# A change to a kernel

A Trainium2 kernel in Tile for eight cores. Each change is traced through the code before it is run; then its result is given, and at the end why.

## The inputs

From the reference program:

~~~python
kernel_name = 'mk_early_fusion_d1_tok_img1024_r4_79979d'
~~~

The reference program's inputs, by name, type and shape, before any split over the cores:

~~~text
x: bfloat16 [16, 3, 96, 96]
txt: bfloat16 [16, 77, 256]
L0_tok_W: bfloat16 [768, 256]
L0_tok_b: bfloat16 [256]
L0_tok_cls_token: bfloat16 [1, 1, 256]
L0_tok_pos_embedding: bfloat16 [1, 37, 256]
L0_tok_gamma: bfloat16 [256]
L0_tok_beta: bfloat16 [256]
L0_attn_W_dq: bfloat16 [128, 256]
L0_attn_W_uq: bfloat16 [256, 128]
L0_attn_W_dkv: bfloat16 [128, 256]
L0_attn_W_uk: bfloat16 [256, 128]
L0_attn_W_uv: bfloat16 [256, 128]
L0_attn_W_o: bfloat16 [256, 256]
L0_ffn_w_gate: bfloat16 [1024, 256]
L0_ffn_w_up: bfloat16 [1024, 256]
L0_ffn_w_down: bfloat16 [256, 1024]
~~~

## The kernel

This version passes the check below.

~~~python
from contextlib import ExitStack
import ml_dtypes
import numpy as np
import concourse.bass as bass
import concourse.tile as tile
from concourse import mybir
F32 = mybir.dt.float32
BF = mybir.dt.bfloat16
HF = mybir.dt.float16
ALU = mybir.AluOpType
ACT = mybir.ActivationFunctionType
AX = mybir.AxisListType
T = 114
E = 256
NH = 16
MAGIC = 1536.0
GROUPS = [list(range(8))]
CORE8 = ("core_a", "core_b", "hbm")
def input_shard_spec():
    return {
        "x": (CORE8, None, None, None),
        "txt": (CORE8, None, None),
        "L0_ffn_w_gate": (CORE8, None),
        "L0_ffn_w_up": (CORE8, None),
        "L0_ffn_w_down": (None, CORE8),
    }
NC_ = 128 + 5 * T
def _positions():
    p0 = np.arange(T)
    p1 = p0.copy()
    p1[:64] = np.arange(64) + 37
    p1[64:101] = np.arange(37)
    return p0, p1
def _consts():
    c = np.zeros((128, NC_), np.float32)
    c[:, :128] = np.eye(128)
    for b, pos in enumerate(_positions()):
        ok = pos[None, :] <= pos[:, None]
        m = np.where(ok, 0.0, -1e30)
        o = 128 + T + 2 * T * b
        c[:T, o : o + T] = m
        c[:T, o + T : o + 2 * T] = m.T
    o = 128
    for i in range(36):
        for r in (1 + i, 65 + i):
            c[i + 1, o + r] = 1
            c[37, o + r] = 1
    for r in (0, 64):
        c[0, o + r] = 1
        c[38, o + r] = 1
    return c.astype(ml_dtypes.bfloat16)
def kernel(tc, ins, outs):
    nc = tc.nc
    out = outs[0]
    W = ins["L0_tok_W"]
    cst_dram = nc.inline_tensor(_consts(), name="cst")
    ET = mybir.EngineType
    with (
        ExitStack() as stack,
        tc.sbuf_pool(name="sb", bufs=1) as sb,
        tc.psum_pool(name="pa", bufs=1) as pa,
    ):
        S = [pa.tile([128, 512], F32, name="S%d" % i) for i in range(4)]
        Q = [pa.tile([128, 512], F32, name="Q%d" % i) for i in range(2)]
        G = [pa.tile([128, 512], F32, name="G%d" % i) for i in range(2)]
        def st_(shape, dt, name):
            return sb.tile(shape, dt, name=name)
        def mm(out, lhsT, rhs, start=True, stop=True):
            nc.tensor.matmul(out, lhsT, rhs, start=start, stop=stop, skip_group_check=True)
        manual = stack.enter_context(ExitStack())
        manual.enter_context(tc.manual_schedule(engines={ET.PE, ET.Activation, ET.DVE, ET.Pool}))
        warm = st_([128, 512], BF, "warm")
        nc.vector.memset(warm[:], 0.0)
        xr = st_([72, 768], BF, "xr")
        nc.sync.dma_start(out=xr[:], in_=ins["x"].rearrange("b c (r p) w -> (b c r) (p w)", p=8))
        cst = st_([128, NC_], BF, "cst")
        nc.scalar.dma_start(out=cst[:, 0 : 128 + T], in_=cst_dram[:, 0 : 128 + T])
        wt = st_([128, 6, E], BF, "wt")
        Wv = W.rearrange("(n q) e -> q n e", q=128)
        nc.sync.dma_start(out=wt[:, 0:3, :], in_=Wv[:, 0:3, :])
        nc.sync.dma_start(out=wt[:, 3:6, :], in_=Wv[:, 3:6, :])
        pbc = st_([39, E], BF, "pbc")
        nc.scalar.dma_start(out=pbc[0:37, :], in_=ins["L0_tok_pos_embedding"][0, :, :])
        nc.gpsimd.dma_start(out=pbc[37:38, :], in_=ins["L0_tok_b"][:].unsqueeze(0))
        nc.gpsimd.dma_start(out=pbc[38:39, :], in_=ins["L0_tok_cls_token"][0, :, :])
        gam = st_([T, E], BF, "gam")
        nc.gpsimd.dma_start(out=gam[:], in_=ins["L0_tok_gamma"][:].partition_broadcast(T))
        tx = st_([T, 2, E], BF, "tx")
        beta = ins["L0_tok_beta"][:]
        txt = ins["txt"]
        fw = st_([128, 3, E], BF, "fw")
        nc.gpsimd.dma_start(out=tx[0:37, 0, :], in_=beta.partition_broadcast(37))
        nc.gpsimd.dma_start(out=fw[:, 0, :], in_=ins["L0_ffn_w_gate"][:, :])
        nc.gpsimd.dma_start(out=tx[64:101, 1, :], in_=beta.partition_broadcast(37))
        nc.gpsimd.dma_start(out=fw[:, 1, :], in_=ins["L0_ffn_w_up"][:, :])
        nc.gpsimd.dma_start(
            out=fw[:, 2, :].rearrange("p (a i) -> p a i", a=2),
            in_=ins["L0_ffn_w_down"].rearrange("(a p) i -> p a i", p=128),
        )
        wuq = st_([128, 2, 128], BF, "wuq")
        nc.sync.dma_start(out=wuq[:], in_=ins["L0_attn_W_uq"].rearrange("(a p) l -> p a l", p=128))
        wdq = st_([128, E], BF, "wdq")
        nc.sync.dma_start(out=wdq[:], in_=ins["L0_attn_W_dq"][:, :])
        nc.scalar.dma_start(out=tx[37:T, 0, :], in_=txt[0, :, :])
        nc.scalar.dma_start(out=tx[0:64, 1, :], in_=txt[1, 0:64, :])
        nc.sync.dma_start(out=tx[101:T, 1, :], in_=txt[1, 64:77, :])
        wuk = st_([128, 2, 128], BF, "wuk")
        nc.sync.dma_start(out=wuk[:], in_=ins["L0_attn_W_uk"].rearrange("(a p) l -> p a l", p=128))
        wdkv = st_([128, E], BF, "wdkv")
        nc.sync.dma_start(out=wdkv[:], in_=ins["L0_attn_W_dkv"][:, :])
        wo = st_([128, 2, E], BF, "wo")
        nc.sync.dma_start(out=wo[:], in_=ins["L0_attn_W_o"].rearrange("(a p) j -> p a j", p=128))
        nc.sync.dma_start(out=cst[:, 128 + T :], in_=cst_dram[:, 128 + T :])
        wuv = st_([128, 2, 128], BF, "wuv")
        nc.gpsimd.dma_start(out=wuv[:], in_=ins["L0_attn_W_uv"].rearrange("(a p) l -> p a l", p=128))
        nc.scalar.preload_act_table_set("natural_log_exp_and_others")
        ident = cst[:, 0:128]
        sel = cst[0:39, 128 : 128 + T]
        o = 128 + T
        maskq = [cst[0:T, o + 2 * T * b : o + 2 * T * b + T] for b in range(2)]
        maskt = [cst[0:T, o + 2 * T * b + T : o + 2 * T * b + 2 * T] for b in range(2)]
        eps = st_([128, 1], F32, "eps")
        nc.vector.memset(eps[:], 1e-5)
        neghalf = st_([128, 1], F32, "neghalf")
        nc.vector.memset(neghalf[:], -0.5)
        onesf = st_([128, 128], F32, "onesf")
        nc.vector.memset(onesf[:], 1.0)
        mq = st_([128, 2, NH, 32], HF, "mq")
        mk = st_([128, 2, NH, 32], HF, "mk")
        xT = st_([128, 12, 37], BF, "xT")
        nc.vector.memset(xT[:, :, 0:1], 0.0)
        nc.vector.memset(mq[:], 0.0)
        nc.vector.memset(mk[:], 0.0)
        negm = [st_([T, NH, 32], BF, "negm%d" % b) for b in range(2)]
        va = [st_([T, NH, 17], HF, "va%d" % b) for b in range(2)]
        for b in range(2):
            nc.vector.memset(negm[b][:], 0.0)
            nc.vector.memset(va[b][:, :, 16:17], 1.0)
        tall = st_([128, 8, 3], F32, "tall")
        wall = [st_([128, 8, E], BF, "wall%d" % t) for t in range(3)]
        oall = [st_([T, 8, n], BF, "oall%d" % i) for i, n in enumerate((E, E))]
        cc = stack.enter_context(
            tc.collective(replica_groups=GROUPS, shared_outs=[t[:] for t in (tall, *wall, *oall)], sems=6)
        )
        fill = Q[0]
        def fillers(n, cols=512):
            for _ in range(n):
                mm(fill[:, 0:cols], warm[:, 0:128], warm[:, 0:cols])
        fillers(5)
        xr2 = st_([72, 6, 8, 16], BF, "xr2")
        nc.vector.tensor_copy(out=xr2[:], in_=xr[:].rearrange("q (p v s) -> q v p s", p=8, v=6))
        for v in range(6):
            mm(
                S[v // 3][:, 72 * (v % 3) : 72 * (v % 3) + 72], xr2[:, v].rearrange("q p s -> q (p s)"),
                ident[0:72, 0:72].rearrange("p (r h) -> p h r", h=2),
            )
        fillers(1)
        for k in range(2):
            nc.vector.tensor_copy(
                out=xT[:, :, 1:].rearrange("p q (r v) -> p q r v", v=6)[:, :, :, 3 * k : 3 * k + 3],
                in_=S[k][:, 0:216].rearrange("p (v q r) -> p q r v", v=3, r=6),
            )
        mm(S[2][0:T, 0:E], sel, pbc[:], True, False)
        for n in range(6):
            c, hf = n // 2, n % 2
            for b in range(2):
                mm(
                    S[2][64 * b : 64 * b + 37, 0:E], xT[:, 6 * hf + 3 * b + c, :],
                    wt[:, n, :], False, n == 5,
                )
        bsel = st_([T, 2], F32, "bsel")
        for b in range(2):
            nc.vector.tensor_reduce(
                out=bsel[:, b : b + 1], in_=ident[0:T, 64 * b : 64 * b + 37], axis=AX.X, op=ALU.add
            )
        nc.vector.tensor_scalar(
            out=bsel[:], in0=bsel[:], scalar1=1e4, scalar2=1e4, op0=ALU.mult, op1=ALU.subtract
        )
        kone = st_([128, 1], F32, "kone")
        nc.vector.tensor_reduce(
            out=kone[:], in_=ident.rearrange("p (i r) -> p i r", r=32)[:, :, 16:17], axis=AX.XY, op=ALU.add
        )
        identh = st_([128, 128], HF, "identh")
        nc.vector.tensor_copy(out=identh[:], in_=ident)
        part = st_([128, 3], F32, "part")
        def absum(i):
            nc.vector.tensor_reduce(
                out=part[:, i : i + 1], in_=fw[:, i, :], axis=AX.X, op=ALU.add, apply_absolute_value=True
            )
        absum(0)
        wuqT = st_([128, E], BF, "wuqT")
        pu_ = G[0]
        for a in range(2):
            mm(pu_[:, 128 * a : 128 * a + 128], wuq[:, a, :], ident)
        nc.scalar.copy(out=wuqT[:], in_=pu_[:, 0:E])
        fillers(1)
        pB = G[1]
        mqT = st_([128, 2, E], HF, "mqT")
        for jb in range(2):
            mm(pB[:, 256 * jb : 256 * jb + 256], wuqT[:, 128 * jb : 128 * jb + 128], wdq[:])
        pA = G[0]
        for cb in range(2):
            mm(pA[:, 256 * cb : 256 * cb + 256], wdq[:, 128 * cb : 128 * cb + 128], wuqT[:])
        wT = st_([128, 3, E], BF, "wT")
        pfw = Q[1]
        def fw_t(i):
            for a in range(2):
                mm(
                    pfw[:, 256 * (i % 2) + 128 * a : 256 * (i % 2) + 128 * a + 128],
                    fw[:, i, 128 * a : 128 * a + 128], ident,
                )
        fillers(1)
        fw_t(0)
        fw_t(1)
        fillers(1)
        h = st_([T, 2, E], F32, "h")
        st0 = st_([T, 6], F32, "st0")
        nc.vector.bn_stats(out=st0[:], in_=S[2][0:T, 0:E])
        mv0 = st_([T, 2], F32, "mv0")
        nc.vector.bn_aggr(out=mv0[:], in_=st0[:])
        t0 = st_([T, E], F32, "t0")
        nc.vector.scalar_tensor_tensor(
            out=t0[:], in0=S[2][0:T, 0:E], scalar=mv0[:, 0:1], in1=gam[:], op0=ALU.subtract, op1=ALU.mult
        )
        rb = st_([T, 2], F32, "rb")
        ln0 = st_([T, 1], F32, "ln0")
        nc.scalar.activation(out=ln0[:], in_=mv0[:, 1:2], func=ACT.Ln, bias=eps[0:T, :])
        def rstd0(b):
            nc.scalar.activation(
                out=rb[:, b : b + 1], in_=ln0[:], func=ACT.Exp, scale=-0.5, bias=bsel[:, b : b + 1]
            )
        rstd0(0)
        nc.scalar.copy(out=mqT[:].rearrange("p k e -> p (k e)"), in_=pB[:])
        rstd0(1)
        x1 = [st_([T, E], HF, "x1%d" % b) for b in range(2)]
        m1 = [st_([T, 2], F32, "m1%d" % b) for b in range(2)]
        s1 = [st_([T, 6], F32, "s1%d" % b) for b in range(2)]
        r1, ln1 = [None, None], [None, None]
        x1T = [st_([128, 2, T], HF, "x1T%d" % b) for b in range(2)]
        def blend(b):
            nc.vector.scalar_tensor_tensor(
                out=h[:, b, :], in0=t0[:], scalar=rb[:, b : b + 1], in1=tx[:, b, :], op0=ALU.mult, op1=ALU.add
            )
        def stats(b):
            nc.vector.bn_stats(out=s1[b][:], in_=h[:, b, :])
            nc.vector.bn_aggr(out=m1[b][:], in_=s1[b][:])
        def rstd1(b):
            ln1[b] = st_([T, 1], F32, "ln1%d" % b)
            r1[b] = st_([T, 1], F32, "r1%d" % b)
            nc.scalar.activation(out=ln1[b][:], in_=m1[b][:, 1:2], func=ACT.Ln, bias=eps[0:T, :])
        def rstd1_exp(b):
            nc.scalar.activation(out=r1[b][:], in_=ln1[b][:], func=ACT.Exp, scale=-0.5)
        def normed(b):
            nc.vector.tensor_scalar(
                out=x1[b][:], in0=h[:, b, :], scalar1=m1[b][:, 0:1], scalar2=r1[b][:], op0=ALU.subtract, op1=ALU.mult
            )
        def x1t(b):
            px = (S[0], G[1])[b]
            for a in range(2):
                mm(px[:, a * T : a * T + T], x1[b][:, 128 * a : 128 * a + 128], identh[0:T, 0:T])
            return px
        def x1_evac(b, px):
            eng = (nc.vector.tensor_copy, nc.scalar.copy)[b]
            eng(out=x1T[b][:].rearrange("p a t -> p (a t)"), in_=px[:, 0 : 2 * T])
        woT = st_([128, 2, E], BF, "woT")
        keffT = st_([128, E], HF, "keffT")
        for kc in range(2):
            for a in range(2):
                mm(
                    S[0][:, 256 * kc + 128 * a : 256 * kc + 128 * a + 128],
                    wo[:, a, 128 * kc : 128 * kc + 128], ident,
                )
        for jb in range(2):
            mm(S[3][:, 0:E], wuk[:, jb, :], mqT[:, jb, :], jb == 0, jb == 1)
        nc.scalar.copy(out=woT[:].rearrange("p k e -> p (k e)"), in_=S[0][:])
        blend(0)
        stats(0)
        rstd1(0)
        rstd1_exp(0)
        nc.scalar.copy(out=keffT[:], in_=S[3][:, 0:E])
        nc.scalar.mul(out=mq[:, :, :, 0:16], in_=pA[:].rearrange("p (k h d) -> p k h d", k=2, d=16), mul=0.25)
        absum(1)
        absum(2)
        def mask(i, m):
            mask_bank(S[i], m)
        def mask_bank(bank, m):
            mm(bank[0:T, 0 : 4 * T], ident[0:T, 0:T], m.unsqueeze(1).to_broadcast([T, 4, T]), True, False)
        mask(1, maskq[0])
        veff = st_([128, E], HF, "veff")
        mv = st_([128, 2, E], HF, "mv")
        for jb in range(2):
            mm(Q[0][:, 0:E], wuv[:, jb, :], woT[:, jb, :], jb == 0, jb == 1)
        normed(0)
        px0 = x1t(0)
        nc.scalar.copy(out=veff[:], in_=Q[0][:, 0:E])
        pD = G[1]
        for cb in range(2):
            mm(pD[:, 256 * cb : 256 * cb + 256], wdkv[:, 128 * cb : 128 * cb + 128], keffT[:])
        mm(S[3][:, 0:3], onesf[:], part[:])
        tot = st_([128, 3], F32, "tot")
        nc.scalar.copy(out=tot[:], in_=S[3][:, 0:3])
        inc = cc.remote_dma_broadcast_einops(tall[:], tot[:], remote_sem=cc.sems[0], repeat="R p f -> S p R f")
        cc.wait_inc(cc.sems[0], inc, acquire=[tall[:]])
        nc.scalar.copy(out=mk[:, :, :, 0:16], in_=pD[:].rearrange("p (k h d) -> p k h d", k=2, d=16))
        for cb in range(2):
            mm(S[2][:, 256 * cb : 256 * cb + 256], wdkv[:, 128 * cb : 128 * cb + 128], veff[:])
        blend(1)
        x1_evac(0, px0)
        qT = [st_([128, 4 * T], HF, "qT%d" % b) for b in range(2)]
        q2 = [st_([128, 4 * T], HF, "q2%d" % b) for b in range(2)]
        kT = [st_([128, 4 * T], HF, "kT%d" % b) for b in range(2)]
        pq, pk = Q, G
        def project(b, m, p):
            for c in range(4):
                for kc in range(2):
                    mm(
                        p[:, c * T : c * T + T], m[:, kc, 4 * c : 4 * c + 4, :].rearrange("p h d -> p (h d)"),
                        x1T[b][:, kc, :], c == 0 and kc == 0, kc == 1,
                    )
        def q_evac(b):
            nc.scalar.copy(out=qT[b][:], in_=pq[b][:, 0 : 4 * T])
        def k_evac(b):
            o, i = kT[b][:], pk[b][:, 0 : 4 * T]
            if b == 0:
                nc.vector.tensor_scalar(out=o, in0=i, scalar1=kone[:], scalar2=None, op0=ALU.add)
            else:
                nc.scalar.activation(out=o, in_=i, func=ACT.Identity, bias=kone[:])
        def vv(b):
            for kc in range(2):
                mm(G[0][0:T, 0:E], x1T[b][:, kc, :], mv[:, kc, :], kc == 0, kc == 1)
        def va_evac(b):
            nc.scalar.copy(
                out=va[b][:, :, 0:16], in_=G[0][0:T, 0:E].rearrange("p (h d) -> p h d", d=16)
            )
        def scores(banks, lhs, rhs):
            for c in range(4):
                ct = slice(c * T, c * T + T)
                for i, bank in banks:
                    r = slice(32 * i, 32 * i + 32)
                    mm(bank[0:T, ct], lhs[r, ct], rhs[r, ct], False, c == 3)
        def row_max(b, i):
            nc.vector.tensor_reduce(
                out=negm[b][:].rearrange("p (c i) r -> p c i r", i=4)[:, :, i, 16],
                in_=S[i][0:T, 0 : 4 * T].rearrange("p (c k) -> p c k", c=4),
                axis=AX.X, op=ALU.max, negate=True,
            )
        def sub_max(b):
            for c in range(4):
                mm(
                    pq[b][:, c * T : c * T + T], negm[b][:, 4 * c : 4 * c + 4, :].rearrange("p h r -> p (h r)"),
                    ident[0:T, 0:T], False, True,
                )
            (nc.scalar.copy, nc.vector.tensor_copy)[b](out=q2[b][:], in_=pq[b][:, 0 : 4 * T])
        ex = [st_([T, 4, 4 * T], BF, "ex%d" % b) for b in range(2)]
        py = G
        def expo(b, i, bank):
            nc.scalar.activation(out=ex[b][:, i, :], in_=bank[0:T, 0 : 4 * T], func=ACT.Exp)
        def pvmm(b, ii):
            for i in ii:
                for c in range(4):
                    hh = 4 * c + i
                    mm(py[b][0:T, 17 * hh : 17 * hh + 17], ex[b][:, i, c * T : c * T + T], va[b][:, hh, :])
        project(0, mq, pq[0])
        project(0, mk, pk[0])
        stats(1)
        rstd1(1)
        nc.vector.tensor_copy(out=wT[:, 0:2, :], in_=pfw[:].rearrange("p (i e) -> p i e", i=2))
        k_evac(0)
        nc.scalar.copy(out=mv[:].rearrange("p k e -> p (k e)"), in_=S[2][:])
        q_evac(0)
        rstd1_exp(1)
        mask(3, maskq[0])
        mask(0, maskq[0])
        mask(2, maskq[0])
        for a in range(2):
            mm(Q[1][:, 128 * a : 128 * a + 128], fw[:, 2, 128 * a : 128 * a + 128], ident)
        nc.scalar.copy(out=wT[:, 2, :], in_=Q[1][:, 0:E])
        wmean = st_([128, 3], F32, "wmean")
        nc.vector.tensor_reduce(out=wmean[:], in_=tall[:].rearrange("p r f -> p f r"), axis=AX.X, op=ALU.add)
        normed(1)
        nc.vector.tensor_scalar(
            out=wmean[:], in0=wmean[:], scalar1=1.0 / (1024 * 256), scalar2=1e-5, op0=ALU.mult, op1=ALU.max
        )
        scores([(i, S[i]) for i in range(4)], qT[0], kT[0])
        px1 = x1t(1)
        x1_evac(1, px1)
        vv(0)
        va_evac(0)
        row_max(0, 0)
        thr = st_([128, 2, 3], F32, "thr")
        for k in range(2):
            nc.vector.tensor_scalar(
                out=thr[:, k, :], in0=wmean[:], scalar1=0.5 - k, scalar2=None, op0=ALU.mult
            )
        for i in range(1, 4):
            row_max(0, i)
        sgn = st_([128, 2, 3, E], BF, "sgn")
        tern = [st_([128, E], BF, "tern%d" % t) for t in range(3)]
        def ternary(eng, i):
            for k in range(2):
                eng.tensor_scalar(
                    out=sgn[:, k, i, :], in0=wT[:, i, :], scalar1=thr[:, k, i : i + 1], scalar2=None,
                    op0=(ALU.is_gt, ALU.is_lt)[k],
                )
            eng.tensor_tensor(out=tern[i][:], in0=sgn[:, 0, i, :], in1=sgn[:, 1, i, :], op=ALU.subtract)
        def share(i):
            inc = cc.remote_dma_broadcast_einops(
                wall[i][:], tern[i][:], remote_sem=cc.sems[1 + i], repeat="R p f -> S p R f"
            )
            cc.wait_inc(cc.sems[1 + i], inc, acquire=[wall[i][:]])
        for i in range(3):
            ternary(nc.gpsimd, i)
            share(i)
        project(1, mq, pq[1])
        q_evac(1)
        project(1, mk, pk[1])
        k_evac(1)
        vv(1)
        va_evac(1)
        for i in (0, 1, 2):
            mask(i, maskq[1])
        scores([(i, S[i]) for i in (0, 1)], qT[1], kT[1])
        row_max(1, 0)
        row_max(1, 1)
        sub_max(0)
        mask(3, maskq[1])
        scores([(i, S[i]) for i in (2, 3)], qT[1], kT[1])
        row_max(1, 2)
        row_max(1, 3)
        mask_bank(S[0], maskt[0])
        mask_bank(Q[0], maskt[0])
        scores([(0, S[0]), (1, Q[0])], kT[0], q2[0])
        expo(0, 0, S[0])
        expo(0, 1, Q[0])
        mask_bank(S[1], maskt[0])
        mask_bank(S[2], maskt[0])
        scores([(2, S[1]), (3, S[2])], kT[0], q2[0])
        expo(0, 2, S[1])
        expo(0, 3, S[2])
        sub_max(1)
        pvmm(0, (0, 1))
        mask_bank(S[3], maskt[1])
        mask_bank(S[0], maskt[1])
        scores([(0, S[3]), (1, S[0])], kT[1], q2[1])
        expo(1, 0, S[3])
        expo(1, 1, S[0])
        mask_bank(Q[0], maskt[1])
        mask_bank(S[1], maskt[1])
        scores([(2, Q[0]), (3, S[1])], kT[1], q2[1])
        expo(1, 2, Q[0])
        expo(1, 3, S[1])
        pvmm(0, (2, 3))
        nc.scalar.preload_act_table(ACT.Silu)
        pvmm(1, range(4))
        h1 = [st_([T, E], F32, "h1%d" % b) for b in range(2)]
        obuf = st_([T, 2, E], BF, "obuf")
        xqT = [st_([128, 2, T], BF, "xqT%d" % b) for b in range(2)]
        sg = [st_([T, 3], F32, "sg%d" % b) for b in range(2)]
        sl = [st_([T, 2, 512], F32, "sl%d" % b) for b in range(2)]
        z = [st_([T, 2, 512], F32, "z%d" % b) for b in range(2)]
        zq = [st_([T, 2, 512], HF, "zq%d" % b) for b in range(2)]
        zT = [st_([128, 8, T], BF, "zT%d" % b) for b in range(2)]
        def small(n, name):
            return st_([T, n], F32, name)
        xqs = [None, None]
        pyv, rs, s2, m2, r2, d, am, qs, qr, sx, ama, rc, qz, sz, sd, pzs = ([None, None] for _ in range(16))
        def alloc(b):
            n = "%d" % b
            pyv[b] = py[b][0:T, 0 : 17 * NH].rearrange("p (h d) -> p h d", d=17)
            rs[b] = small(NH, "rs" + n)
            s2[b], m2[b] = small(6, "s2" + n), small(2, "m2" + n)
            for one, w, nm in (
                (r2, 1, "r2"), (am, 1, "am"), (qs, 1, "qs"), (qr, 1, "qr"), (sx, 1, "sx"), (ama, 2, "ama"),
                (rc, 2, "rc"), (qz, 1, "qz"), (sz, 1, "sz"), (sd, 1, "sd"), (d, E, "d"),
            ):
                one[b] = small(w, nm + n)
            xqs[b] = st_([T, E], HF, "xq" + n)
        def head_sum(b):
            nc.vector.reciprocal(out=rs[b][:], in_=pyv[b][:, :, 16])
        def head_norm(b):
            nc.vector.tensor_tensor(
                out=h1[b][:].rearrange("p (h d) -> p h d", d=16), in0=pyv[b][:, :, 0:16],
                in1=rs[b][:].unsqueeze(2).to_broadcast([T, NH, 16]), op=ALU.mult,
            )
        def resid2(b):
            nc.vector.tensor_add(out=h1[b][:], in0=h1[b][:], in1=h[:, b, :])
        def stats2(b):
            nc.vector.bn_stats(out=s2[b][:], in_=h1[b][:])
        def aggr2(b):
            nc.vector.bn_aggr(out=m2[b][:], in_=s2[b][:])
            nc.gpsimd.tensor_scalar(
                out=r2[b][:], in0=m2[b][:, 1:2], scalar1=1e-5, scalar2=1e-10, op0=ALU.add, op1=ALU.mult
            )
            nc.gpsimd.tensor_tensor(out=r2[b][:], in0=r2[b][:], in1=neghalf[0:T], op=ALU.pow)
        def center2(b):
            nc.vector.tensor_scalar(
                out=d[b][:], in0=h1[b][:], scalar1=m2[b][:, 0:1], scalar2=None, op0=ALU.subtract
            )
        def amax2(b):
            nc.vector.tensor_reduce(out=am[b][:], in_=d[b][:], axis=AX.X, op=ALU.max, apply_absolute_value=True)
        def quant2(b):
            nc.vector.reciprocal(out=qs[b][:], in_=am[b][:])
            nc.vector.tensor_scalar(
                out=qr[b][:], in0=qs[b][:], scalar1=r2[b][:], scalar2=127.0, op0=ALU.min, op1=ALU.mult
            )
            nc.vector.tensor_scalar(
                out=xqs[b][:], in0=d[b][:], scalar1=qr[b][:], scalar2=MAGIC, op0=ALU.mult, op1=ALU.add
            )
            nc.gpsimd.tensor_scalar(
                out=sx[b][:], in0=am[b][:], scalar1=r2[b][:], scalar2=1.0, op0=ALU.mult, op1=ALU.max
            )
            nc.gpsimd.tensor_scalar(
                out=sg[b][:], in0=wmean[0:T, :], scalar1=sx[b][:], scalar2=1e-5 / 127.0, op0=ALU.mult, op1=ALU.mult
            )
        pxq = [None, None]
        def xq_t(b):
            pxq[b] = G[b]
            for a in range(2):
                mm(pxq[b][:, a * T : a * T + T], xqs[b][:, 128 * a : 128 * a + 128], identh[0:T, 0:T])
        def xq_evac(b):
            nc.scalar.activation(
                out=xqT[b][:].rearrange("p a t -> p (a t)"), in_=pxq[b][:, 0 : 2 * T], func=ACT.Copy, bias=-MAGIC
            )
        def gate_up(b, hf):
            for t in range(2):
                for kc in range(2):
                    mm(
                        S[2 * hf + t][0:T, :], xqT[b][:, kc, :],
                        wall[t][:, 4 * hf : 4 * hf + 4, 128 * kc : 128 * kc + 128], kc == 0, kc == 1,
                    )
            nc.scalar.activation(
                out=sl[b][:, hf, :], in_=S[2 * hf][0:T, :], func=ACT.Silu, scale=sg[b][:, 0:1]
            )
        def zmul(b, hf):
            nc.vector.scalar_tensor_tensor(
                out=z[b][:, hf, :], in0=S[2 * hf + 1][0:T, :], scalar=sg[b][:, 1:2], in1=sl[b][:, hf, :],
                op0=ALU.mult, op1=ALU.mult,
            )
        def zmax(b, hf):
            nc.vector.tensor_reduce(
                out=ama[b][:, hf : hf + 1], in_=z[b][:, hf, :], axis=AX.X, op=ALU.max, apply_absolute_value=True
            )
        def zrec(b, hf):
            nc.vector.reciprocal(out=rc[b][:, hf : hf + 1], in_=ama[b][:, hf : hf + 1])
        def zclip(b):
            nc.vector.tensor_scalar(out=rc[b][:, 0:1], in0=rc[b][:, 0:1], scalar1=1e5, scalar2=None, op0=ALU.min)
        def zscale(b):
            nc.vector.tensor_scalar(
                out=qz[b][:], in0=rc[b][:, 1:2], scalar1=rc[b][:, 0:1], scalar2=127.0, op0=ALU.min, op1=ALU.mult
            )
            nc.gpsimd.tensor_scalar(
                out=sz[b][:], in0=ama[b][:, 1:2], scalar1=ama[b][:, 0:1], scalar2=1e-5, op0=ALU.max, op1=ALU.max
            )
            nc.gpsimd.tensor_scalar(
                out=sd[b][:], in0=sz[b][:], scalar1=wmean[0:T, 2:3], scalar2=1.0 / 127.0, op0=ALU.mult, op1=ALU.mult
            )
        def zquant(b):
            zv, zo = (t[b][:].rearrange("p h f -> p (h f)") for t in (z, zq))
            nc.vector.tensor_scalar(
                out=zo[:, 0:640], in0=zv[:, 0:640], scalar1=qz[b][:], scalar2=MAGIC, op0=ALU.mult, op1=ALU.add
            )
            nc.scalar.activation(
                out=zo[:, 640:1024], in_=zv[:, 640:1024], func=ACT.Copy, scale=qz[b][:], bias=MAGIC
            )
        def zq_t(b):
            pzs[b] = Q
            for hf in range(2):
                for a in range(4):
                    mm(pzs[b][hf][:, a * T : a * T + T], zq[b][:, hf, 128 * a : 128 * a + 128], identh[0:T, 0:T])
        def z_evac(b, hf):
            o = zT[b][:, 4 * hf : 4 * hf + 4, :].rearrange("p a t -> p (a t)")
            i = pzs[b][hf][:, 0 : 4 * T]
            if b == 1 and hf == 1:
                nc.vector.tensor_scalar(out=o, in0=i, scalar1=-MAGIC, scalar2=None, op0=ALU.add)
            else:
                nc.scalar.activation(out=o, in_=i, func=ACT.Copy, bias=-MAGIC)
        pd = [None, None]
        def down(b, cols=slice(0, E)):
            pd[b] = G[b if cols.start == 0 else 0]
            n = cols.stop - cols.start
            for a in range(8):
                mm(pd[b][0:T, 0:n], zT[b][:, a, :], wall[2][:, a, cols], a == 0, a == 7)
        def result(b, cols):
            nc.vector.scalar_tensor_tensor(
                out=obuf[:, b, cols], in0=pd[b][0:T, 0 : cols.stop - cols.start], scalar=sd[b][:],
                in1=h1[b][:, cols], op0=ALU.mult, op1=ALU.add,
            )
        def send(b, sem, cols):
            return cc.remote_dma_broadcast_einops(
                oall[b][:, :, cols], obuf[:, b, cols], remote_sem=sem, repeat="R p f -> S p R f"
            )
        def store(b):
            oo = out.rearrange("(r b) t e -> b t r e", b=2)[b]
            if b == 0:
                nc.sync.dma_start(out=oo, in_=oall[b][:])
            else:
                nc.sync.dma_start(out=oo[37:101], in_=oall[b][0:64])
                nc.scalar.dma_start(out=oo[0:37], in_=oall[b][64:101])
                nc.sync.dma_start(out=oo[101:T], in_=oall[b][101:T])
        def fillers2(n, bank):
            for _ in range(n):
                mm(bank[:], warm[:, 0:128], warm[:])
        alloc(0)
        alloc(1)
        head_sum(0)
        head_norm(0)
        resid2(0)
        stats2(0)
        head_sum(1)
        aggr2(0)
        center2(0)
        head_norm(1)
        amax2(0)
        resid2(1)
        quant2(0)
        fillers2(6, Q[1])
        xq_t(0)
        fillers2(2, Q[1])
        stats2(1)
        xq_evac(0)
        gate_up(0, 0)
        gate_up(0, 1)
        aggr2(1)
        center2(1)
        amax2(1)
        quant2(1)
        xq_t(1)
        xq_evac(1)
        zmul(0, 0)
        gate_up(1, 0)
        zmul(0, 1)
        gate_up(1, 1)
        zmax(0, 0)
        zrec(0, 0)
        zmax(0, 1)
        zclip(0)
        zrec(0, 1)
        zmul(1, 0)
        zscale(0)
        zquant(0)
        zmul(1, 1)
        fillers2(2, G[1])
        zq_t(0)
        z_evac(0, 0)
        z_evac(0, 1)
        zmax(1, 0)
        zrec(1, 0)
        zmax(1, 1)
        zclip(1)
        zrec(1, 1)
        down(0)
        zscale(1)
        zquant(1)
        result(0, slice(0, E))
        inc = send(0, cc.sems[4], slice(0, E))
        cc.wait_inc(cc.sems[4], inc, acquire=[oall[0][:]])
        store(0)
        zq_t(1)
        z_evac(1, 0)
        z_evac(1, 1)
        halves = [slice(0, 128), slice(128, 256)]
        inc = 0
        for cols in halves:
            down(1, cols)
            result(1, cols)
            inc += send(1, cc.sems[5], cols)
        cc.wait_inc(cc.sems[5], inc, acquire=[oall[1][:]])
        store(1)
~~~

## The check

Each version is built for the chip and then run in the instruction-level simulator with its race detector on. The run must end, and the outputs must be finite and agree with the reference within bounds. A version can fail by a data race, a semaphore race, a deadlock, NaN or inf, wrong values, a read of memory that it has not written, or a refusal by the build. The simulator fills memory that was never written with NaN and refuses most reads of bytes that still belong to an earlier tile. Tile gives a tile its slot at its first write; tiles of one tag take their slots in the order in which the code first writes them, while other ready work may be reordered; a deadlock over slots is found when the kernel is built.

## Change 1, to the kernel above

~~~diff
--- before.py
+++ after.py
@@ -365,34 +365,41 @@
         stats(1)
         rstd1(1)
         nc.vector.tensor_copy(out=wT[:, 0:2, :], in_=pfw[:].rearrange("p (i e) -> p i e", i=2))
-        k_evac(0)
+        rstd1_exp(1)
         nc.scalar.copy(out=mv[:].rearrange("p k e -> p (k e)"), in_=S[2][:])
         q_evac(0)
-        rstd1_exp(1)
+        normed(1)
         mask(3, maskq[0])
+        px1 = x1t(1)
+        x1_evac(1, px1)
+        k_evac(0)
         mask(0, maskq[0])
         mask(2, maskq[0])
-        for a in range(2):
-            mm(Q[1][:, 128 * a : 128 * a + 128], fw[:, 2, 128 * a : 128 * a + 128], ident)
-        nc.scalar.copy(out=wT[:, 2, :], in_=Q[1][:, 0:E])
         wmean = st_([128, 3], F32, "wmean")
         nc.vector.tensor_reduce(out=wmean[:], in_=tall[:].rearrange("p r f -> p f r"), axis=AX.X, op=ALU.add)
-        normed(1)
         nc.vector.tensor_scalar(
             out=wmean[:], in0=wmean[:], scalar1=1.0 / (1024 * 256), scalar2=1e-5, op0=ALU.mult, op1=ALU.max
         )
         scores([(i, S[i]) for i in range(4)], qT[0], kT[0])
-        px1 = x1t(1)
-        x1_evac(1, px1)
-        vv(0)
-        va_evac(0)
+        project(1, mq, pq[1])
+        for a in range(2):
+            mm(G[0][:, 128 * a : 128 * a + 128], fw[:, 2, 128 * a : 128 * a + 128], ident)
+        nc.scalar.copy(out=wT[:, 2, :], in_=G[0][:, 0:E])
+        q_evac(1)
+        project(1, mk, pk[1])
+        k_evac(1)
         row_max(0, 0)
         thr = st_([128, 2, 3], F32, "thr")
         for k in range(2):
             nc.vector.tensor_scalar(
                 out=thr[:, k, :], in0=wmean[:], scalar1=0.5 - k, scalar2=None, op0=ALU.mult
             )
-        for i in range(1, 4):
+        for i in range(1, 2):
+            row_max(0, i)
+        mask(0, maskq[1])
+        vv(0)
+        va_evac(0)
+        for i in range(2, 4):
             row_max(0, i)
         sgn = st_([128, 2, 3, E], BF, "sgn")
         tern = [st_([128, E], BF, "tern%d" % t) for t in range(3)]
@@ -411,14 +418,10 @@
         for i in range(3):
             ternary(nc.gpsimd, i)
             share(i)
-        project(1, mq, pq[1])
-        q_evac(1)
-        project(1, mk, pk[1])
-        k_evac(1)
+        mask(1, maskq[1])
         vv(1)
         va_evac(1)
-        for i in (0, 1, 2):
-            mask(i, maskq[1])
+        mask(2, maskq[1])
         scores([(i, S[i]) for i in (0, 1)], qT[1], kT[1])
         row_max(1, 0)
         row_max(1, 1)
@@ -434,11 +437,10 @@
         expo(0, 1, Q[0])
         mask_bank(S[1], maskt[0])
         mask_bank(S[2], maskt[0])
+        sub_max(1)
         scores([(2, S[1]), (3, S[2])], kT[0], q2[0])
         expo(0, 2, S[1])
         expo(0, 3, S[2])
-        sub_max(1)
-        pvmm(0, (0, 1))
         mask_bank(S[3], maskt[1])
         mask_bank(S[0], maskt[1])
         scores([(0, S[3]), (1, S[0])], kT[1], q2[1])
@@ -449,7 +451,7 @@
         scores([(2, Q[0]), (3, S[1])], kT[1], q2[1])
         expo(1, 2, Q[0])
         expo(1, 3, S[1])
-        pvmm(0, (2, 3))
+        pvmm(0, range(4))
         nc.scalar.preload_act_table(ACT.Silu)
         pvmm(1, range(4))
         h1 = [st_([T, E], F32, "h1%d" % b) for b in range(2)]
~~~

### Trace

1. Hunks in order.
- Hunk 1a: `rstd1_exp(1)` moves up to where `k_evac(0)` stood. `normed(1)`, `x1t(1)` (bank G1) and `x1_evac(1)` move ahead of `k_evac(0)`, which slides down behind `mask(3, maskq[0])`.
- Hunk 1b: the transpose of `fw[:, 2]` moves from bank Q1, before the scores, to bank G0, after `project(1, mq, pq[1])`. `wT[:, 2, :]` is now copied from G0.
- Hunk 1c: `project(1, ...)`, `q_evac(1)` and `k_evac(1)` move ahead of `row_max(0, 0)` (Q1, G1).
- Hunk 1d: `row_max(0, i)` splits into i=1 and i=2,3, with `mask(0, maskq[1])` (S0), `vv(0)` and `va_evac(0)` (G0) between.
- Hunk 2: `mask(1, maskq[1])` precedes `vv(1)`, and `mask(2, maskq[1])` follows `va_evac(1)`.
- Hunk 3: `sub_max(1)` (Q1) moves before the second `scores(..., kT[0], q2[0])`, and `pvmm(0, (0, 1))` goes.
- Hunk 4: `pvmm(0, (2, 3))` becomes `pvmm(0, range(4))`.
No tile, shape or semaphore is added.

2. Early norm of batch 1. `rstd1(1)` makes `ln1[1]` and `r1[1]` and writes `ln1[1]`. `rstd1_exp(1)` follows and writes `r1[1]`. `normed(1)` reads `h[:, 1, :]` (from `blend(1)`), `m1[1]` (from `stats(1)`) and `r1[1]`. All are written earlier in program order, under those names. `x1t(1)` then reads `x1[1]`. No read precedes its write.

3. Bank G1. Does `x1t(1)` overwrite live data? G1 held `pD`, read by the `nc.scalar.copy(out=mk[...], in_=pD...)` placed before `project(0, ...)`. G1 is free at the new place. `x1_evac(1, px1)` reads columns 0 to 227 into `x1T[1]`. Only then does `project(1, mk, pk[1])` write G1, and `k_evac(1)` reads it. The next writer of G1 is `pvmm(1, range(4))`. Closed.

4. Bank G0, now with an extra tenant. Program order of accesses:
- `project(0, mk, pk[0])` writes 456 columns; `k_evac(0)` (VectorE) reads them.
- The two `fw[:, 2]` matmuls write columns 0:256; the ScalarE copy fills `wT[:, 2, :]`.
- `vv(0)` writes 0:256; `va_evac(0)` reads.
- `vv(1)` writes; `va_evac(1)` reads.
- `pvmm(0, range(4))` writes 0:272.
Is `k_evac(0)` still ahead of the new transpose, having been delayed? Yes: it stands before `mask(0, maskq[0])`, and the transpose follows `project(1, mq, pq[1])`. Each tenant is read before the next writes, and Tile creates those waits, serializing two engines on one bank. The transpose matmuls use default start and stop, so a=1 clears the bits of a=0's columns but not its data; nothing accumulates there. `vv(0)` starts at kc=0, so stale bits do not matter.

5. Bank Q1. `sub_max` uses start False and must add onto the q projection. For b=1 the base is in `pq[1]`, Q1. Does the moved weight transpose destroy it? With its old target Q1 it would, placed after `project(1, mq, pq[1])`, but the target was changed to G0. Order on Q1: `fw_t(0)`, `fw_t(1)`; the `wT[:, 0:2, :]` copy; `project(1, mq, pq[1])`; `q_evac(1)`; `sub_max(1)`; then `fillers2(6, Q[1])` much later. In `project`, only c=0, kc=0 carries start, which clears the whole bank's bits. c=1, kc=0 overwrites on clear bits, kc=1 adds, and likewise to c=3. All 456 bits stay set, so `sub_max(1)` adds. The PSUM page of the Trainium skill gives exactly this rule. The base survives.

6. Bank Q0 for `sub_max(0)`: after `project(0, mq, pq[0])` nothing writes Q0 until `sub_max(0)`; the new lines touch Q1, G0, G1 and S. Then `q2[0]` is copied, and `mask_bank(Q[0], maskt[0])` follows. Intact.

7. Score banks, first pass. `mask(3)`, `mask(0)`, `mask(2)` with `maskq[0]` come before `scores`, and `mask(1, maskq[0])` much earlier. Old tenants: S3 (`tot`) was read, S0 (`px0`) was read by `x1_evac(0, px0)`, and S2 was read by the `mv` copy, which stays above `mask(2, maskq[0])`. `scores` reads `kT[0]` and `qT[0]`; `k_evac(0)` and `q_evac(0)` are both earlier. Good.

8. Second masks. S0: `row_max(0, 0)` is above `mask(0, maskq[1])`. S1: `row_max(0, 1)` (from `range(1, 2)`) is above `mask(1, maskq[1])`. S2: `row_max(0, 2)` (from `range(2, 4)`) is above `mask(2, maskq[1])`. S3: `row_max(0, 3)` is above `mask(3, maskq[1])`, unmoved. The split loops cover 1, 2, 3 once. Each mask opens a group in its bank with start True, and nothing else writes that bank before the matching `scores`; `vv` uses G0 and `sub_max(0)` uses Q0. Accumulation stays right.

9. Operands of the early `project(1, ...)`: `x1T[1]` comes from `x1_evac(1, px1)` above it; `mq` and `mk` have both been filled. `vv(0)` needs `mv`, copied from S2 before its mask, and `x1T[0]`, which nothing rewrites. `va[0]` is complete before any `pvmm(0, ...)`.

10. `sub_max(1)` earlier. It reads all 16 heads of `negm[1]`, so i=0..3 must be done. `row_max(1, 2)` and `row_max(1, 3)` stand before `mask_bank(S[0], maskt[0])`, which is still above it. It splits the masks of S1 and S2 from their scores, but writes only Q1, so those banks' bits remain. The VectorE copy gives `q2[1]`, used later by `scores(..., kT[1], q2[1])`.

11. Removing `pvmm(0, (0, 1))`: `range(4)` covers i=0..3 for 16 heads, each a start-and-stop matmul into its own 17 columns of G0. `ex[0]` is a tile apart from `ex[1]`, so `expo(1, ...)` does not overwrite it. The call precedes `head_sum(0)`. No head is lost or duplicated.

12. Later reuse of S and Q banks: S3 for `maskt[1]` follows `row_max(1, 3)`; S0 follows `expo(0, 0, S[0])`; Q0 follows `expo(0, 1, Q[0])`; S1 follows `expo(0, 2, S[1])`. `gate_up` comes later. These reads are all above their overwrites.

13. Could the fixed engine orders deadlock? Tile's waits for data point from a line to earlier lines, and PE, ScalarE, VectorE and GpSimd run in written order, so one core's waits for data form no cycle. Across cores, the `tot` broadcast is issued before the moved region and depends on nothing in it; `wmean` waits only for it. `tern[2]` needs `wT[:, 2, :]`, whose chain (`k_evac(0)`, PE transpose, ScalarE copy) needs no `wall` data. The shares and their semaphores 1 to 3 are unchanged.

14. Row tiles: within `scores`, different i go to different banks. The added neighbours (`project(1, ...)`, G0 transposes, `vv`) write other banks than the scores beside them. Operand legality: the G0 transpose has the same shapes and dtypes as at Q1, with ScalarE reading PSUM. No GpSimd operand is in PSUM and no space grows.

15. Weighing. No fault was found. The riskiest new access is the weight transpose into G0, closed by `k_evac(0)` above it and `nc.scalar.copy(out=wT[:, 2, :], in_=G[0][:, 0:E])` before `vv(0)`; retargeting it also preserves Q1 for `sub_max(1)`. The forecast is a pass.

Verdict before the run: it passes the check (chance of passing: 94 in 100).

### Result

The version passed the check.

## Why change 1 passed

A near version produced NaN or inf:

~~~text
concourse.bass_interp.WorkerFailure: Worker process crashed during simulation: 1 (exit code 1), 2 (exit code 1), 3 (exit code 1), 4 (exit code 1), 5 (exit code 1), 6 (exit code 1), 7 (exit code 1), 8 (exit code 1)
Worker 1 raised bass_rust.NonfiniteError: dt.float32@S0_100_set:[[512, 114], [1, 456]]_acted has 4805 nonfinite elements, 9.243228685749463%
(The other workers' errors are in this exception's `raised`, and on stderr.)
~~~

From that version to this one:

~~~diff
--- before.py
+++ after.py
@@ -389,7 +389,4 @@
         project(1, mk, pk[1])
         k_evac(1)
-        mask(0, maskq[1])
-        vv(0)
-        va_evac(0)
         row_max(0, 0)
         thr = st_([128, 2, 3], F32, "thr")
@@ -398,5 +395,10 @@
                 out=thr[:, k, :], in0=wmean[:], scalar1=0.5 - k, scalar2=None, op0=ALU.mult
             )
-        for i in range(1, 4):
+        for i in range(1, 2):
+            row_max(0, i)
+        mask(0, maskq[1])
+        vv(0)
+        va_evac(0)
+        for i in range(2, 4):
             row_max(0, i)
         sgn = st_([128, 2, 3, E], BF, "sgn")
~~~

Change 1 could most easily have broken at bank S0. `mask(0, maskq[1])` now comes up among the batch 0 maxima, and its matmul has start True, so it overwrites the batch 0 scores there. The line that keeps it right is `row_max(0, 0)`, which stands above it; `row_max(0, 1)` likewise stands above `mask(1, maskq[1])`, and `row_max(0, 2)` above `mask(2, maskq[1])`.

The near version placed `mask(0, maskq[1])` before `row_max(0, 0)`. Tile keeps that written order on S0, so no race is reported. The maximum is then taken over a bare mask. Each row of `maskq[1]` holds a 0 on its diagonal, so the result is 0 instead of the score maximum, and `sub_max(0)` subtracts nothing for heads 0, 4, 8 and 12. `expo(0, 0, S[0])` then exponentiates raw scores.

The message names `S0`, shape 114 by 456, `acted`, with 4805 nonfinite of 51984, which is 9.24%. Overflow of the exponential fits that. That the call is `expo(0, 0, S[0])`, not the later `expo(1, 1, S[0])`, is likely; the message does not name it.

The deciding rule comes from the code: a bank's maximum must be read, in written order, before the next mask opens that bank.

The trace in hindsight. The forecast was right. Step 8 decided it: it sets `row_max(0, 0)` above `mask(0, maskq[1])`, the very order that the near version broke, and counts 1, 2 and 3 once each across the split loops. Step 15 ranked the G0 transpose as riskier, but the S0 order had already been closed. The pass settles, for the simulator, the reuse of G0, the base kept in Q1 for `sub_max(1)`, and the merged `pvmm(0, range(4))`. The chip was not run.

To carry over. When a change moves the mask that reopens a score bank up among the row maxima, check bank by bank that the old scores' `row_max` is written above it; reversed, no race need be reported, and the lost maximum shows only later in the exponential.
